# A change to a kernel

A Trainium2 kernel in raw Bass for eight cores. Each change is traced through the code before it is run; then its result is given, and at the end why.

## The inputs

The reference program's inputs, by name, type and shape, before any split over the cores:

~~~text
L0_attn_hidden_states: float32 [8, 512, 128]
L0_attn_Wq: float32 [128, 128]
L0_attn_bq: float32 [128]
L0_attn_Wk: float32 [128, 128]
L0_attn_bk: float32 [128]
L0_attn_Wv: float32 [128, 128]
L0_attn_bv: float32 [128]
L0_attn_Wo: float32 [128, 128]
L0_attn_bo: float32 [128]
L0_attn_dist_emb: float32 [73, 8]
L0_ffn_Win: float32 [128, 64]
L0_ffn_bin_: float32 [64]
L0_ffn_W1: float32 [64, 16]
L0_ffn_b1: float32 [64, 16]
L0_ffn_W2: float32 [64, 16]
L0_ffn_b2: float32 [64]
L0_ffn_Wout: float32 [64, 128]
L0_ffn_bout: float32 [128]
~~~

## The kernel

This version passes the check below.

~~~python
from contextlib import ExitStack
import numpy as np
import concourse.bass as bass
from concourse import mybir
from concourse.bass_utils import run_bass_kernel_spmd
F32 = mybir.dt.float32
F16 = mybir.dt.float16
ALU = mybir.AluOpType
ACT = mybir.ActivationFunctionType
AX_X = mybir.AxisListType.X
NCORES = 8
L, H = 512, 128
NH, D = 16, 8
LEFT, RIGHT = 64, 8
NPOS = LEFT + RIGHT + 1
M, INNER = 64, 16
P = 128
LT = L // P
LN_EPS = 1e-5
SCALE = float(D) ** -0.5
VW = 16
GQ = 16
NPAIR = L // GQ
HG = NH // 2
CH = 64
NCH = L // CH
GC = CH // GQ
BQ = 32
NEXP = NCH * LT
J = 4
NBLK = L // J
CB = CH // J
PARTS = 4
MROW = 3 * 2 * D
RBEG = GQ + RIGHT
RTILE = P
KR, KL = 0, L - RBEG
KW = KL + L
KT0 = RTILE - RBEG
TW = KW - KT0
TL = L - RTILE
YOFF = P + LEFT - J
YL = YOFF + P
YROFF = -J
YR = P + J
YLEN = YL + YR
E_WQ, E_WK, E_ID, E_COL = 0, H, 2 * H, 3 * H
COL_BQ, COL_BK, COL_EL, COL_ER, COL_BIN, COL_B2, COL_BV = range(7)
NCOL = 7
E_M4 = E_COL + NCOL
E_M8 = E_M4 + J
E_TL, E_TR, E_LO, E_NLO = (E_M8 + HG + n for n in range(4))
E_END = E_M8 + HG + 4
L_WV, L_WO, L_WIN, L_WOUT = 0, H, 2 * H, 2 * H + M
L_ROW = L_WOUT + 2 * H
L_W1 = L_ROW + 2 * H
L_B1, L_W2 = L_W1 + INNER, L_W1 + 2 * INNER
L_END = L_W1 + 3 * INNER
Q_BANK, K_BANK = 0, 1
B0 = 3
O_BANK = 7
AHEAD = 7
VSTEP = AHEAD + LT + 1
SUMS, TURN, OUT = range(3)
def events():
    ev = []
    for lt in range(LT):
        done = VSTEP + 2 * LT * lt + LT
        ev += [(done + 1, SUMS, lt), (done + 2, TURN, lt), (done + 3, OUT, lt)]
    return ev
EVENTS = events()
NSTEP = EVENTS[-1][0] + 1
def row_chunk(k):
    if k == NPAIR - 1:
        return NCH - 1
    return k // GC - 1 if k % GC == 0 and GC <= k < NPAIR else None
def ring_banks(k):
    return [0, 1, 2] + ([O_BANK] if k <= VSTEP - 2 else []) + ([B0 + 2, B0 + 3] if k <= AHEAD - 2 else [])
def ring_plan():
    order = [2, 0, O_BANK, 1, B0 + 2, B0 + 3]
    user, plan = {}, {}
    for k in range(NPAIR):
        for who in [("max", 2 * k), ("max", 2 * k + 1)] + ([("row", row_chunk(k))] if row_chunk(k) is not None else []):
            bank = next(b for b in order if b in ring_banks(k))
            plan[who] = bank, user.get(bank)
            user[bank] = who
            order.remove(bank)
            order.append(bank)
    return plan, user
PLAN, _ = ring_plan()
def last_user(banks, before):
    return max(n for (what, n), (bank, _) in PLAN.items() if what == "max" and bank in banks and n < 2 * before)
def in_band(rt, first, n):
    lt = first // P
    if rt == lt:
        return True
    if rt < lt:
        return rt * P + P - 1 > first - LEFT
    return rt * P < first + n - 1 + RIGHT
def build(nc, x, early, late, toep_raw, out):
    q_d = [nc.dram_tensor(f"q_heads_{n}", [2, 4, 2, D, L], F16, kind="Internal").ap() for n in ("hi", "lo")]
    k_d = [nc.dram_tensor(f"keys_{n}", [2, 4, 2 * D, TW], F16, kind="Internal").ap() for n in ("hi", "lo")]
    with ExitStack() as ctx:
        def sb(name, shape, dt=F32):
            return ctx.enter_context(nc.sbuf_tensor(name, shape, dt))
        def pb(name, shape):
            return ctx.enter_context(nc.psum_tensor(name, shape, F32))
        def sem(name):
            return ctx.enter_context(nc.semaphore(name))
        base = sb("base", [P, LT, H])
        ew = sb("ew", [P, E_END])
        lw = sb("lw", [P, L_END])
        traw = sb("traw", [P, YLEN])
        toep = sb("toep", [P, YLEN], F16)
        tlow = sb("tlow", [P, YLEN], F16)
        colc = sb("colc", [P, 5])
        stats = sb("stats", [P, LT, 6])
        mv = sb("mv", [P, LT, 2])
        var = sb("var", [P, LT])
        std = sb("std", [P, LT])
        tmp = sb("tmp", [P, 3, LT])
        rstd = sb("rstd", [P, LT])
        warm = sb("warm", [P, 2])
        xn = sb("xn", [P, LT, H])
        xT = sb("xT", [P, L])
        qnh = sb("qnh", [P, L], F16)
        qnl = sb("qnl", [P, L], F16)
        kh = sb("kh", [P, KW], F16)
        kl = sb("kl", [P, TW], F16)
        bqc = sb("bqc", [P, NH, NBLK], F16)
        bq3 = sb("bq3", [P, NBLK, NH, J], F16)
        m4h = sb("m4h", [P, J], F16)
        qjh = sb("qjh", [P, J, NBLK], F16)
        qjl = sb("qjl", [P, J, NBLK], F16)
        ident16 = sb("ident16", [P, P], F16)
        sel = sb("sel", [P, 2, NH, PARTS, D], F16)
        bd = sb("bd", [P, NPAIR, GQ // J, HG, J], F16)
        kst = sb("kst", [P, 4, TW], F16)
        qbd = sb("qbd", [P, 4, 2, L], F16)
        vrow = sb("vrow", [P, LT, NH, VW])
        prob = sb("prob", [P, 2, LT, P // BQ, NH, BQ])
        osb = sb("osb", [P, L])
        rden = sb("rden", [P, NH])
        onorm = sb("onorm", [P, NH, D])
        oT = sb("oT", [P, P])
        mcol = sb("mcol", [P, NCH, 2, 2, GC // 2], F16)
        mrow = sb("mrow", [GC, 2, 2 * P], F16)
        rows = sb("rows", [P, H])
        s_in = sb("s_in", [P, L // 2])
        relu = sb("relu", [P, INNER, L // 2])
        gT = sb("gT", [P, L // 2])
        ps = pb("ps", [P, 8, L])
        ps_b, ps_o = ps[:, B0:B0 + 4], ps[:, O_BANK]
        ident = ew[:, E_ID:E_ID + P]
        def col(n):
            return ew[:, E_COL + n:E_COL + n + 1]
        d_x, d_early, d_late, d_toep = sem("d_x"), sem("d_early"), sem("d_late"), sem("d_toep")
        d_kst, d_qbd = sem("d_kst"), sem("d_qbd")
        d_q, d_k = ([sem(f"{n}_{x}") for x in ("hi", "lo")] for n in ("d_q", "d_k"))
        c_stats, c_var, c_rstd, c_col, c_xn = sem("c_stats"), sem("c_var"), sem("c_rstd"), sem("c_col"), sem("c_xn")
        t_full, c_xTa, c_xTd = sem("t_full"), sem("c_xTa"), sem("c_xTd")
        q_full, k_full, v_full, s_full, b_sel = sem("q_full"), sem("k_full"), sem("v_full"), sem("s_full"), sem("b_sel")
        c_qn, c_qnl, c_qjl, c_kh, c_kl, c_toep, c_toepl = (sem(n) for n in ("c_qn", "c_qnl", "c_qjl", "c_kh", "c_kl", "c_toep", "c_toepl"))
        c_sel, c_bqc, h_turn, c_id = sem("c_sel"), sem("c_bqc"), sem("h_turn"), sem("c_id")
        c_v, c_s, c_base, c_rows, c_m4 = sem("c_v"), sem("c_s"), sem("c_base"), sem("c_rows"), sem("c_m4")
        c_qj, c_bd, c_qbd0, c_kst0, c_po = sem("c_qj"), sem("c_bd"), sem("c_qbd0"), sem("c_kst0"), sem("c_po")
        c_bq0, c_bqp = sem("c_bq0"), sem("c_bqp")
        a_full, a_free, b_full, e_done = sem("a_full"), sem("a_free"), sem("b_full"), sem("e_done")
        p_done, o_free, s_rec = sem("p_done"), sem("o_free"), sem("s_rec")
        w_full, w_free, o_full, o_ev = sem("w_full"), sem("w_free"), sem("o_full"), sem("o_ev")
        r_full, g_step, d_out = sem("r_full"), sem("g_step"), sem("d_out")
        d_m = [sem("d_m0"), sem("d_m1")]
        NQDMA = 12
        NG = 10
        NBD = 5
        def load_diagonal(eng, a, x):
            for g in range(2):
                for r in range(2):
                    row = 64 * g + 2 * D * a + D * r
                    eng.dma_start(qbd[row:row + D, :, r], q_d[x][g, :, r].rearrange("s d q -> d s q")).then_inc(d_qbd, 16)
        def load_keys(eng, a, x):
            for g in range(2):
                row = 64 * g + 2 * D * a
                eng.dma_start(kst[row:row + 2 * D], k_d[x][g].rearrange("s r k -> r s k")).then_inc(d_kst, 16)
        def spread_head(op, h):
            return op(bd[:, :, :, h].rearrange("p u b j -> p (u b) j"), qnh[:].rearrange("p (b j) -> p b j", j=J), ew[:, E_M8 + h:E_M8 + h + 1], None, ALU.mult)
        with nc.Block() as block:
            @block.sync
            def _(sp):
                sp.dma_start(base[:], x.rearrange("(t p) f -> p t f", p=P)).then_inc(d_x, 16)
                sp.dma_start(traw[:], toep_raw).then_inc(d_toep, 16)
                sp.dma_start(lw[:], late).then_inc(d_late, 16)
                sp.wait_ge(c_qn, 1)
                sp.dma_start(q_d[0].rearrange("g s r d q -> (g s r d) q"), qnh[:]).then_inc(d_q[0], 16)
                sp.wait_ge(c_qnl, 1)
                sp.dma_start(q_d[1].rearrange("g s r d q -> (g s r d) q"), qnl[:]).then_inc(d_q[1], 16)
                sp.wait_ge(d_q[0], 16)
                sp.wait_ge(c_qbd0, 1)
                load_diagonal(sp, 0, 0)
                load_diagonal(sp, 1, 0)
                sp.wait_ge(d_q[1], 16)
                load_diagonal(sp, 2, 1)
                for c in range(NCH):
                    sp.wait_ge(w_free, c + 1)
                    for u in range(2):
                        dst = bass.AP(qbd, MROW * 8 * L + CH * c + 2 * GQ * u, [[64 * 8 * L, 2], [L, HG], [1, 2 * GQ]])
                        src = bass.AP(mrow, (u * 2 + c % 2) * 2 * P, [[2 * 4 * P, 2], [2 * GQ, HG], [1, 2 * GQ]])
                        sp.dma_start(dst, src).then_inc(d_m[c % 2], 16)
                for n in range(LT):
                    sp.wait_ge(o_ev, 3 * n + 3)
                    sp.dma_start(out[n * P:(n + 1) * P], base[:, n]).then_inc(d_out, 16)
                sp.wait_ge(d_out, 16 * LT)
            @block.gpsimd
            def _(pool):
                ones = float(np.array([0x3C003C00], np.uint32).view(np.float32)[0])
                nc.gpsimd.memset(kst[:].rearrange("p s k -> p (s k)").bitcast(F32), ones).then_inc(c_kst0, 1)
                nc.gpsimd.memset(sel[:].rearrange("p x h a d -> p (x h a d)").bitcast(F32), 0.0).then_inc(c_sel, 1)
                nc.gpsimd.memset(qbd[:].rearrange("p s r q -> p (s r q)").bitcast(F32), 0.0).then_inc(c_qbd0, 1)
                pool.wait_ge(d_early, 16)
                nc.gpsimd.tensor_copy(m4h[:], ew[:, E_M4:E_M4 + J]).then_inc(c_m4, 1)
                nc.gpsimd.tensor_copy(ident16[:], ident).then_inc(c_id, 1)
                pool.wait_ge(c_sel, 1)
                for x, a in ((0, 0), (0, 1), (1, 2)):
                    nc.gpsimd.tensor_copy(sel[:, x, :, a], ident.rearrange("p (h d) -> p h d", d=D)).then_inc(c_sel, 1)
                pool.wait_ge(d_late, 16)
                nc.gpsimd.tensor_tensor(rows[:], lw[:, L_ROW:L_ROW + H], lw[:, L_ROW + H:L_ROW + 2 * H], ALU.add).then_inc(c_rows, 1)
                pool.wait_ge(c_m4, 1)
                pool.wait_ge(c_bqc, 4)
                for n in range(1, NCH):
                    for first in (CB * n, CB * n + 8):
                        b = slice(first, first + 8)
                        shape = [P, 8, NH, J]
                        nc.gpsimd.tensor_tensor(bq3[:, b], bqc[:, :, b].rearrange("p h b -> p b h").unsqueeze(3).broadcast_to(shape),
                                                m4h[:].unsqueeze(1).unsqueeze(1).broadcast_to(shape), ALU.mult).then_inc(c_bqp, 1)
                w2 = lw[:, L_W2:L_W2 + INNER].unsqueeze(2).broadcast_to([P, INNER, L // 2])
                n = 0
                for first in (0, INNER // 2):
                    pool.wait_ge(r_full, first + INNER // 2)
                    half = relu[:, first:first + INNER // 2]
                    nc.gpsimd.tensor_tensor(half, half, w2[:, first:first + INNER // 2], ALU.mult).then_inc(g_step, 1)
                    n += 1
                    for m in (4, 2, 1):
                        pool.wait_ge(g_step, n)
                        nc.gpsimd.tensor_tensor(half[:, 0:m], half[:, 0:m], half[:, m:2 * m], ALU.add).then_inc(g_step, 1)
                        n += 1
                    if first == 0:
                        pool.wait_ge(g_step, n)
                        nc.gpsimd.tensor_scalar(relu[:, 0], relu[:, 0], 1.0, col(COL_B2), ALU.mult, ALU.add).then_inc(g_step, 1)
                        n += 1
                pool.wait_ge(g_step, n)
                nc.gpsimd.tensor_tensor(gT[:], relu[:, 0], relu[:, INNER // 2], ALU.add).then_inc(g_step, 1)
                pool.wait_ge(c_xn, LT)
                pool.wait_ge(c_rows, 1)
                nc.gpsimd.tensor_tensor(base[:], base[:], rows[:].unsqueeze(1).broadcast_to([P, LT, H]), ALU.add).then_inc(c_base, 1)
            @block.tensor
            def _(pe):
                def wait_bank(before):
                    if before:
                        what, n = before
                        pe.wait_ge(a_free if what == "max" else w_free, n + 1)
                def max_pair(p):
                    order = []
                    for n, s in enumerate((1, 0)):
                        bank, before = PLAN["max", 2 * p + n]
                        order.append((s, bank))
                        wait_bank(before)
                    if p % GC == 0 and p > 0:
                        pe.wait_ge(c_bqp, 2 * (p // GC))
                    c1 = min(L, GQ * p + RBEG)
                    for k0, k1, off in ((0, c1, KL), (c1, L, KR - RBEG)):
                        if k1 > k0:
                            for s, bank in order[::-1]:
                                rows64 = slice(64 * s, 64 * s + 64)
                                w = bd[rows64, p].rearrange("p b h j -> p (b h j)")
                                nc.tensor.matmul(ps[:, bank, k0:k1], w, kh[rows64, off + k0:off + k1], start=(k0 == 0), stop=True,
                                                 skip_group_check=True, tile_position=(64 * s, 0))
                    for s, bank in order:
                        for b in range(GQ // J):
                            q0 = GQ * p + J * b
                            k0 = max(0, q0 - LEFT)
                            y = k0 - q0 + YOFF
                            m = nc.tensor.matmul(ps[32 * b:32 * b + 32, bank, k0:c1], bq3[:, q0 // J, HG * s:HG * s + HG].rearrange("p h j -> p (h j)"),
                                                 toep[:, y:y + c1 - k0], start=False, stop=True, skip_group_check=True,
                                                 tile_position=(0, 32 * b))
                        m.then_inc(a_full, 1)
                n_turn = [0]
                def exp_unit(i):
                    c, rt = i // LT, i % LT
                    lt = c * CH // P
                    k0 = RTILE * (rt - 1) if rt > lt else TL + P * rt
                    y0 = YL + P * rt + YROFF if rt > lt else P * rt + YOFF
                    if i >= 2:
                        pe.wait_ge(e_done, i - 1)
                    if i == 1:
                        pe.wait_ge(a_free, last_user((B0 + 2, B0 + 3), NPAIR) + 1)
                    if rt == 0:
                        pe.wait_ge(d_m[c % 2], 16 * 2 * (c // 2 + 1))
                    q0, bank = CH * c, 2 * (i % 2)
                    blocks = [q for q in range(q0, q0 + CH, J) if in_band(rt, q, J)]
                    if not blocks:
                        for s in range(4):
                            for g in range(2):
                                rows64 = slice(64 * g, 64 * g + 64)
                                m = nc.tensor.matmul(ps_b[:, bank + g, 2 * CH * s:2 * CH * (s + 1)].rearrange("p (r q) -> p r q", r=2),
                                                     kst[rows64, s, k0:k0 + P], qbd[rows64, s, :, q0:q0 + CH],
                                                     start=(s == 0), stop=True, skip_group_check=True, tile_position=(64 * g, 0))
                    else:
                        banks = [ps_b[:, bank + n].rearrange("p (h q) -> p h q", q=BQ) for n in range(2)]
                        n_turn[0] += 1
                        for turn in range(2):
                            if turn:
                                pe.wait_ge(h_turn, n_turn[0])
                            for s in range(4):
                                for g in range(2):
                                    n = (g + turn) % 2
                                    rows64, h = slice(64 * g, 64 * g + 64), 8 * g + 2 * s
                                    m = nc.tensor.matmul(banks[n][:, h:h + 2], kst[rows64, s, k0:k0 + P], qbd[rows64, s, :, q0 + BQ * n:q0 + BQ * (n + 1)],
                                                         start=(turn == 0 and s == 0), stop=True, skip_group_check=True, tile_position=(64 * g, 0))
                            if not turn:
                                m.then_inc(h_turn, 1)
                            for q in blocks[turn * len(blocks) // 2:(turn + 1) * len(blocks) // 2]:
                                n, at = (q - q0) // BQ, q % BQ
                                m = nc.tensor.matmul(banks[n][:, :, at:at + J], toep[:, y0 - q:y0 - q + P], bq3[:, q // J],
                                                     start=False, stop=True, skip_group_check=True)
                    m.then_inc(b_full, 1)
                def values(lt, rt):
                    if rt == 0:
                        if lt:
                            pe.wait_ge(o_ev, 3 * lt)
                        else:
                            pe.wait_ge(a_free, last_user((O_BANK,), NPAIR) + 1)
                    pe.wait_ge(e_done, LT * (2 * lt + 1) + rt + 1)
                    for h in range(NH):
                        m = nc.tensor.matmul(ps_o[32 * (h % 4):32 * (h % 4) + VW, h // 4 * P:(h // 4 + 1) * P], vrow[:, rt, h],
                                             prob[:, lt % 2, rt, :, h], start=(rt == 0 and h < 4), stop=(rt == LT - 1),
                                             skip_group_check=True, tile_position=(0, 32 * (h % 4)))
                    m.then_inc(p_done, 1)
                def row(c):
                    bank, before = PLAN["row", c]
                    wait_bank(before)
                    pe.wait_ge(a_free, 2 * GC * (c + 1))
                    for n in range(2):
                        m = nc.tensor.matmul(ps[0:GC, bank, n * P:(n + 1) * P], mcol[:, c, n].rearrange("p s u -> p (s u)"), ident16[:],
                                             start=(n == 0), stop=True, skip_group_check=True)
                    m.then_inc(w_full, 1)
                def event(what, i):
                    if what == SUMS:
                        pe.wait_ge(o_free, i + 1)
                        for qd in range(4):
                            m = nc.tensor.transpose(ps_o[:, qd * P:(qd + 1) * P], osb[:, qd * P:(qd + 1) * P], ident)
                    if what == TURN:
                        pe.wait_ge(o_ev, 3 * i + 1)
                        m = nc.tensor.transpose(ps_o[:, 0:P], onorm[:].rearrange("p h d -> p (h d)"), ident)
                    if what == OUT:
                        pe.wait_ge(o_ev, 3 * i + 2)
                        pe.wait_ge(g_step, NG)
                        nc.tensor.matmul(ps_o[:, 0:P], oT[:], lw[:, L_WO:L_WO + H], start=True, stop=False)
                        o = L_WOUT + i // 2 * H
                        m = nc.tensor.matmul(ps_o[:, 0:P], gT[:, i % 2 * P:(i % 2 + 1) * P], lw[:, o:o + H], start=False, stop=True)
                    m.then_inc(o_full, 1)
                pe.wait_ge(d_early, 16)
                for n in range(LT):
                    pe.wait_ge(c_xn, n + 1)
                    nc.tensor.transpose(ps_b[:, n, 0:P], xn[:, n], ident).then_inc(t_full, 1)
                pe.wait_ge(c_xTa, 2)
                pe.wait_ge(c_xTd, 2)
                nc.tensor.matmul(ps[:, Q_BANK], ew[:, E_WQ:E_WQ + H], xT[:], start=True, stop=True).then_inc(q_full, 1)
                nc.tensor.matmul(ps[:, K_BANK], ew[:, E_WK:E_WK + H], xT[:], start=True, stop=True).then_inc(k_full, 1)
                pe.wait_ge(c_sel, 4)
                for x in range(2):
                    if x:
                        pe.wait_ge(c_qjl, 1)
                    else:
                        pe.wait_ge(c_qj, 1)
                    for h in range(NH):
                        for j in range(J):
                            o = h % 4 * NBLK
                            m = nc.tensor.matmul(ps_b[32 * j:32 * j + 32, h // 4, o:o + NBLK],
                                                 sel[:, x, h].rearrange("p a d -> p (a d)"), (qjl if x else qjh)[:, j],
                                                 start=(x == 0 and h % 4 == 0), stop=True, skip_group_check=True, tile_position=(0, 32 * j))
                m.then_inc(b_sel, 1)
                pe.wait_ge(d_late, 16)
                pe.wait_ge(c_po, 2)
                for h in range(2):
                    m = nc.tensor.matmul(ps_o[M * h:M * h + M, 0:L // 2], lw[:, L_WIN:L_WIN + M], xT[:, h * (L // 2):(h + 1) * (L // 2)],
                                         start=True, stop=True)
                m.then_inc(s_full, 1)
                pe.wait_ge(c_bd, 2)
                pe.wait_ge(c_kh, 2)
                pe.wait_ge(c_qjl, 1)
                pe.wait_ge(c_qnl, 1)
                pe.wait_ge(c_toepl, 2)
                pe.wait_ge(c_bq0, 1)
                pe.wait_ge(c_id, 1)
                for k in range(NSTEP):
                    if k == 1:
                        pe.wait_ge(c_bq0, 2)
                        pe.wait_ge(c_s, 1)
                        pe.wait_ge(c_kl, 2)
                    if k == 2:
                        pe.wait_ge(c_bqc, 4)
                    if k < NPAIR:
                        max_pair(k)
                        if row_chunk(k) is not None:
                            row(row_chunk(k))
                    if k == 2:
                        for n in range(LT):
                            m = nc.tensor.matmul(ps_b[:, 0, n * P:(n + 1) * P], xT[:, n * P:(n + 1) * P], lw[:, L_WV:L_WV + H],
                                                 start=(n == 0), stop=True, skip_group_check=True)
                        m.then_inc(v_full, 1)
                    i = k - AHEAD
                    if i == 0:
                        pe.wait_ge(d_kst, 16 * 6)
                        pe.wait_ge(d_qbd, 16 * NQDMA)
                        pe.wait_ge(c_v, 1)
                        pe.wait_ge(c_po, 1)
                    if 0 <= i < NEXP:
                        exp_unit(i)
                    i -= LT + 1
                    if 0 <= i < NEXP and i % (2 * LT) < LT:
                        values(i // (2 * LT), i % (2 * LT))
                    for step, what, i in EVENTS:
                        if step == k:
                            event(what, i)
            @block.vector
            def _(dve):
                def row(c):
                    dve.wait_ge(w_full, c + 1)
                    if c >= 2:
                        dve.wait_ge(d_m[c % 2], 16 * 2 * (c // 2))
                    src = ps[0:GC, PLAN["row", c][0], 0:2 * P]
                    nc.vector.tensor_copy(mrow[:, c % 2].rearrange("m (h x j) -> m x h j", h=HG, j=J),
                                          src.rearrange("m (x h j) -> m x h j", h=HG, j=J)).then_inc(w_free, 1)
                def event(what, i):
                    dve.wait_ge(o_full, 3 * i + 1 + what)
                    if what == SUMS:
                        sums = ps_o.rearrange("p (h i) -> p h i", h=NH)
                        nc.vector.reciprocal(rden[:], sums[:, :, D]).then_inc(s_rec, 1)
                        dve.wait_ge(s_rec, i + 1)
                        nc.vector.tensor_tensor(onorm[:], sums[:, :, 0:D], rden[:].unsqueeze(2).broadcast_to([P, NH, D]), ALU.mult).then_inc(o_ev, 1)
                    if what == TURN:
                        nc.vector.tensor_scalar(oT[:], ps_o[:, 0:P], col(COL_BV), None, ALU.add).then_inc(o_ev, 1)
                    if what == OUT:
                        dve.wait_ge(c_base, 1)
                        nc.vector.tensor_tensor(base[:, i], base[:, i], ps_o[:, 0:P], ALU.add).then_inc(o_ev, 1)
                nc.vector.memset(vrow[:, :, :, D:VW], 1.0).then_inc(c_po, 1)
                nc.vector.memset(ps_o, 0.0).then_inc(c_po, 1)
                dve.wait_ge(d_early, 16)
                for n, e in enumerate((E_TL, E_TR)):
                    nc.vector.tensor_scalar(colc[:, n:n + 1], ew[:, e:e + 1], ew[:, E_NLO:E_NLO + 1], None, ALU.mult).then_inc(c_col, 1)
                nc.vector.scalar_tensor_tensor(out=colc[:, 2:3], in0=col(COL_ER), scalar=col(COL_EL), in1=col(COL_BK),
                                               op0=ALU.subtract, op1=ALU.add).then_inc(c_col, 1)
                dve.wait_ge(d_x, 16)
                for n in range(LT):
                    m = nc.vector.bn_stats(stats[:, n], base[:, n])
                m.then_inc(c_stats, 1)
                dve.wait_ge(c_stats, 1)
                for n in range(LT):
                    m = nc.vector.bn_aggr(mv[:, n], stats[:, n])
                m.then_inc(c_stats, 1)
                dve.wait_ge(c_stats, 2)
                nc.vector.tensor_scalar(var[:], mv[:, :, 1], LN_EPS, None, ALU.add).then_inc(c_var, 1)
                dve.wait_ge(c_var, 2)
                nc.vector.reciprocal(tmp[:, 0], std[:]).then_inc(c_rstd, 1)
                dve.wait_ge(c_rstd, 1)
                nc.vector.scalar_tensor_tensor(out=tmp[:, 1], in0=tmp[:, 0], scalar=-0.5, in1=tmp[:, 0], op0=ALU.mult, op1=ALU.mult).then_inc(c_rstd, 1)
                dve.wait_ge(c_rstd, 2)
                nc.vector.tensor_tensor(tmp[:, 2], tmp[:, 1], var[:], ALU.mult).then_inc(c_rstd, 1)
                dve.wait_ge(c_rstd, 3)
                nc.vector.scalar_tensor_tensor(out=rstd[:], in0=tmp[:, 2], scalar=1.5, in1=tmp[:, 0], op0=ALU.add, op1=ALU.mult).then_inc(c_rstd, 1)
                dve.wait_ge(c_rstd, 4)
                for n in range(LT):
                    nc.vector.tensor_scalar(xn[:, n], base[:, n], mv[:, n, 0:1], rstd[:, n:n + 1], ALU.subtract, ALU.mult).then_inc(c_xn, 1)
                for n in (1, 3):
                    dve.wait_ge(t_full, n + 1)
                    nc.vector.tensor_copy(xT[:, n * P:(n + 1) * P], ps_b[:, n, 0:P]).then_inc(c_xTd, 1)
                dve.wait_ge(c_toep, 2)
                for y0, y1, e in ((0, YL, E_TL), (YL, YLEN, E_TR)):
                    nc.vector.scalar_tensor_tensor(out=toep[:, y0:y1], in0=traw[:, y0:y1], scalar=ew[:, e:e + 1],
                                                   in1=tlow[:, y0:y1], op0=ALU.subtract, op1=ALU.subtract).then_inc(c_toepl, 1)
                dve.wait_ge(c_qn, 1)
                for h in range(NBD):
                    m = spread_head(nc.vector.tensor_scalar, h)
                m.then_inc(c_bd, 1)
                dve.wait_ge(c_qj, 1)
                nc.vector.scalar_tensor_tensor(out=qjl[:], in0=ps[:, Q_BANK].rearrange("p (b j) -> p j b", j=J), scalar=col(COL_BQ), in1=qjh[:],
                                               op0=ALU.add, op1=ALU.subtract).then_inc(c_qjl, 1)
                nc.vector.scalar_tensor_tensor(out=qnl[:], in0=ps[:, Q_BANK], scalar=col(COL_BQ), in1=qnh[:], op0=ALU.add, op1=ALU.subtract).then_inc(c_qnl, 1)
                dve.wait_ge(c_kh, 2)
                nc.vector.scalar_tensor_tensor(out=kl[:, 0:TL], in0=ps[:, K_BANK, RTILE:L], scalar=colc[:, 2:3], in1=kh[:, KT0:KL],
                                               op0=ALU.add, op1=ALU.subtract).then_inc(c_kl, 1)
                dve.wait_ge(b_sel, 1)
                dve.wait_ge(c_m4, 1)
                for u in range(GC):
                    shape = [P, GQ // J, NH, J]
                    b = slice(u * GQ // J, (u + 1) * GQ // J)
                    m = nc.vector.tensor_tensor(bq3[:, b], ps_b.rearrange("p n (h b) -> p b (n h)", h=4)[:, b].unsqueeze(3).broadcast_to(shape),
                                                m4h[:].unsqueeze(1).unsqueeze(1).broadcast_to(shape), ALU.mult)
                    if u == 0:
                        m.then_inc(c_bq0, 1)
                        nc.vector.scalar_tensor_tensor(out=kl[:, TL:TW], in0=ps[:, K_BANK], scalar=col(COL_BK), in1=kh[:, KL:KW],
                                                       op0=ALU.add, op1=ALU.subtract).then_inc(c_kl, 1)
                m.then_inc(c_bq0, 1)
                for k in range(NSTEP):
                    if k < NPAIR:
                        for n, s in enumerate((1, 0)):
                            dve.wait_ge(a_full, 2 * k + n + 1)
                            u = k % GC
                            nc.vector.tensor_reduce(mcol[:, k // GC, u % 2, s, u // 2:u // 2 + 1], ps[:, PLAN["max", 2 * k + n][0]], AX_X, ALU.max,
                                                    negate=True).then_inc(a_free, 1)
                            if row_chunk(k) is not None and n == (k == NPAIR - 1):
                                row(row_chunk(k))
                    for step, what, i in EVENTS:
                        if step == k:
                            event(what, i)
            @block.scalar
            def _(act):
                act.dma_start(ew[:], early).then_inc(d_early, 16)
                act.wait_ge(d_early, 16)
                nc.scalar.activation(warm[:, 0:1], ew[:, E_ID:E_ID + 1], ACT.Sqrt)
                act.wait_ge(c_var, 1)
                nc.scalar.activation(std[:], var[:], ACT.Sqrt).then_inc(c_var, 1)
                nc.scalar.activation(warm[:, 1:2], ew[:, E_ID:E_ID + 1], ACT.Exp)
                act.wait_ge(d_toep, 16)
                act.wait_ge(c_col, 2)
                lo = ew[:, E_LO:E_LO + 1]
                nc.scalar.activation(tlow[:, 0:YL], traw[:, 0:YL], ACT.Identity, bias=colc[:, 0:1], scale=lo).then_inc(c_toep, 1)
                nc.scalar.activation(tlow[:, YL:YLEN], traw[:, YL:YLEN], ACT.Identity, bias=colc[:, 1:2], scale=lo).then_inc(c_toep, 1)
                for n in (0, 2):
                    act.wait_ge(t_full, n + 1)
                    nc.scalar.copy(xT[:, n * P:(n + 1) * P], ps_b[:, n, 0:P]).then_inc(c_xTa, 1)
                act.wait_ge(q_full, 1)
                nc.scalar.activation(qnh[:], ps[:, Q_BANK], ACT.Identity, bias=col(COL_BQ), scale=1.0).then_inc(c_qn, 1)
                nc.scalar.activation(qjh[:], ps[:, Q_BANK].rearrange("p (b j) -> p j b", j=J), ACT.Identity, bias=col(COL_BQ), scale=1.0).then_inc(c_qj, 1)
                act.wait_ge(k_full, 1)
                act.wait_ge(c_col, 3)
                nc.scalar.activation(kh[:, KL:KW], ps[:, K_BANK], ACT.Identity, bias=col(COL_BK), scale=1.0).then_inc(c_kh, 1)
                nc.scalar.activation(kh[:, KR:KL], ps[:, K_BANK, RBEG:L], ACT.Identity, bias=colc[:, 2:3], scale=1.0).then_inc(c_kh, 1)
                act.wait_ge(c_kh, 2)
                act.dma_start(k_d[0].rearrange("g s r k -> (g s r) k"), kh[:, KT0:KW]).then_inc(d_k[0], 16)
                act.wait_ge(c_qn, 1)
                for h in range(NBD, HG):
                    m = nc.scalar.activation(bd[:, :, :, h].rearrange("p u b j -> p (u b) j"), qnh[:].rearrange("p (b j) -> p b j", j=J),
                                             ACT.Copy, scale=ew[:, E_M8 + h:E_M8 + h + 1])
                m.then_inc(c_bd, 1)
                act.wait_ge(s_full, 1)
                nc.scalar.activation(s_in[:], ps_o[:, 0:L // 2], ACT.Identity, bias=col(COL_BIN), scale=1.0).then_inc(c_s, 1)
                act.wait_ge(c_kl, 2)
                act.dma_start(k_d[1].rearrange("g s r k -> (g s r) k"), kl[:]).then_inc(d_k[1], 16)
                act.wait_ge(c_bq0, 2)
                for n in range(4):
                    nc.scalar.copy(bqc[:, 4 * n:4 * n + 4].rearrange("p h b -> p (h b)"), ps_b[:, n]).then_inc(c_bqc, 1)
                act.wait_ge(d_k[0], 16)
                act.wait_ge(c_kst0, 1)
                load_keys(act, 0, 0)
                load_keys(act, 2, 0)
                act.wait_ge(v_full, 1)
                nc.scalar.copy(vrow[:, :, :, 0:D], ps_b[:, 0].rearrange("p (n h d) -> p n h d", n=LT, h=NH)).then_inc(c_v, 1)
                act.wait_ge(d_k[1], 16)
                load_keys(act, 1, 1)
                def mlp_relu(k):
                    nc.scalar.activation(relu[:, k], s_in[:], ACT.Relu, bias=lw[:, L_B1 + k:L_B1 + k + 1],
                                         scale=lw[:, L_W1 + k:L_W1 + k + 1]).then_inc(r_full, 1)
                act.wait_ge(c_s, 1)
                act.wait_ge(d_late, 16)
                for k in range(INNER // 2):
                    mlp_relu(k)
                def take_sums(lt):
                    act.wait_ge(p_done, LT * (lt + 1))
                    if lt:
                        act.wait_ge(o_full, 3 * lt - 2)
                    nc.scalar.copy(osb[:], ps_o).then_inc(o_free, 1)
                for i in range(NEXP):
                    c, rt = i // LT, i % LT
                    lt = c * CH // P
                    act.wait_ge(b_full, i + 1)
                    if lt >= 2:
                        act.wait_ge(p_done, LT * (lt - 2) + rt + 1)
                    q = c % 2 * 2
                    dst = prob[:, lt % 2, rt, q:q + 2]
                    src = ps_b[:, 2 * (i % 2):2 * (i % 2) + 2].rearrange("p n m -> p (n m)")
                    if any(in_band(rt, first, J) for first in range(c * CH, c * CH + CH, J)):
                        dst, src = dst.rearrange("p n h q -> p (n h q)"), src
                    else:
                        dst, src = dst.rearrange("p n h q -> p h n q"), src.rearrange("p (h n q) -> p h n q", n=2, q=BQ)
                    nc.scalar.activation(dst, src, ACT.Exp, scale=SCALE).then_inc(e_done, 1)
                    if i < INNER // 2:
                        mlp_relu(INNER // 2 + i)
                    if i % (2 * LT) == 1 and i > 1:
                        take_sums(i // (2 * LT) - 1)
                take_sums(LT - 1)
def lay_out(a):
    def f(name):
        return np.asarray(a[name])
    emb = f("L0_attn_dist_emb")
    p = np.arange(P)
    part = p // D % PARTS
    low = (part == 1).astype(np.float32)
    early = np.concatenate([
        f("L0_attn_Wq").T, f("L0_attn_Wk").T, np.eye(P, dtype=np.float32),
        f("L0_attn_bq")[:, None], f("L0_attn_bk")[:, None], emb[0][p % D][:, None], emb[NPOS - 1][p % D][:, None],
        f("L0_ffn_bin_")[p % M][:, None], f("L0_ffn_b2")[p % M][:, None],
        f("L0_attn_bv")[:, None], (p[:, None] // 32 == np.arange(J)).astype(np.float32),
        (p[:, None] // D % HG == np.arange(HG)).astype(np.float32),
        np.where(part < 3, emb[0][p % D], 0)[:, None], np.where(part < 3, emb[NPOS - 1][p % D], 0)[:, None],
        low[:, None], -low[:, None]], axis=1)
    wout = np.zeros((P, 2, H), np.float32)
    for h in range(2):
        wout[M * h:M * h + M, h] = f("L0_ffn_Wout")
    rows = [np.broadcast_to(f(n)[None], (P, H)) for n in ("L0_attn_bo", "L0_ffn_bout")]
    inner = [np.concatenate([f(n)] * 2, axis=0) for n in ("L0_ffn_W1", "L0_ffn_b1", "L0_ffn_W2")]
    late = np.concatenate([f("L0_attn_Wv").T, f("L0_attn_Wo").T, f("L0_ffn_Win"), wout.reshape(P, 2 * H), *rows, *inner], axis=1)
    y = np.concatenate([np.arange(YL) - YOFF, np.arange(YR) - YROFF])
    at = np.clip(y[None] - (p // 32)[:, None], -LEFT, RIGHT) + LEFT
    raw = np.where(part[:, None] < 3, emb[at, (p % D)[:, None]], 0).astype(np.float32)
    return {n: np.ascontiguousarray(v) for n, v in (("early", early), ("late", late), ("toep_raw", raw))}
def build_program():
    nc = bass.Bass("TRN2", target_bir_lowering=False)
    shapes = (("x", [L, H]), ("early", [P, E_END]), ("late", [P, L_END]), ("toep_raw", [P, YLEN]))
    ins = [nc.dram_tensor(n, s, F32, kind="ExternalInput").ap() for n, s in shapes]
    build(nc, *ins, nc.dram_tensor("out", [L, H], F32, kind="ExternalOutput").ap())
    return nc
def kernel(**inputs):
    hidden = np.asarray(inputs["L0_attn_hidden_states"])
    weights = lay_out(inputs)
    per_core = [{"x": np.ascontiguousarray(hidden[c]), **weights} for c in range(NCORES)]
    r = run_bass_kernel_spmd(build_program(), per_core, core_ids=list(range(NCORES)))
    return np.stack([r.results[c]["out"] for c in range(NCORES)])
~~~

## The check

Each version is built for the chip and then run in the instruction-level simulator with its race detector on. The run must end, and the outputs must be finite and agree with the reference within bounds. A version can fail by a data race, a semaphore race, a deadlock, NaN or inf, wrong values, a read of memory that it has not written, or a refusal by the build. The simulator fills memory that was never written with NaN and refuses most reads of bytes that still belong to an earlier tile. The race detector takes semaphore waits and drains, with what follows from them, as order. Queue order serves between TensorE's matmuls and transposes, except in the row-tile case below; on another engine it does not order a compute instruction's write after an earlier compute instruction's read, whatever the distance. It also counts as data races, when nothing orders them, two engines on one PSUM bank and 32-partition quadrant, reads included; two matmuls from different row tiles of one tiling mode into one bank and quadrant; and two Pool instructions in which different Q7 cores both read or both write the same 16 partitions, the cores being counted from each operand's start partition. A wait on an engine's compute instruction covers its earlier compute instructions. Most reads of SBUF or PSUM bytes last written under another tensor's name are refused, padding included.

## Change 1, to the kernel above

~~~diff
--- before.py
+++ after.py
@@ -121,6 +121,7 @@
         tmp = sb("tmp", [P, 3, LT])
         rstd = sb("rstd", [P, LT])
         warm = sb("warm", [P, 2])
+        idle = sb("idle", [P, L], F16)
         xn = sb("xn", [P, LT, H])
         xT = sb("xT", [P, L])
         qnh = sb("qnh", [P, L], F16)
@@ -168,6 +169,7 @@
         a_full, a_free, b_full, e_done = sem("a_full"), sem("a_free"), sem("b_full"), sem("e_done")
         p_done, o_free, s_rec = sem("p_done"), sem("o_free"), sem("s_rec")
         w_full, w_free, o_full, o_ev = sem("w_full"), sem("w_free"), sem("o_full"), sem("o_ev")
+        c_idle = sem("c_idle")
         r_full, g_step, d_out = sem("r_full"), sem("g_step"), sem("d_out")
         d_m = [sem("d_m0"), sem("d_m1")]
         NQDMA = 12
@@ -358,6 +360,13 @@
                         o = L_WOUT + i // 2 * H
                         m = nc.tensor.matmul(ps_o[:, 0:P], gT[:, i % 2 * P:(i % 2 + 1) * P], lw[:, o:o + H], start=False, stop=True)
                     m.then_inc(o_full, 1)
+                def keep_busy(n, bank, cols=L):
+                    for _ in range(n):
+                        nc.tensor.matmul(ps[:, bank, 0:cols], idle[:, 0:P], idle[:, 0:cols], start=True, stop=True)
+                pe.wait_ge(c_idle, 1)
+                keep_busy(10, 2)
+                pe.wait_ge(d_x, 16)
+                keep_busy(9, 2)
                 pe.wait_ge(d_early, 16)
                 for n in range(LT):
                     pe.wait_ge(c_xn, n + 1)
@@ -409,6 +418,10 @@
                                                  start=(n == 0), stop=True, skip_group_check=True)
                         m.then_inc(v_full, 1)
                     i = k - AHEAD
+                    if k < AHEAD:
+                        if k == 3:
+                            pe.wait_ge(c_bqc, 4)
+                        keep_busy(2, B0 + 1, L // 2)
                     if i == 0:
                         pe.wait_ge(d_kst, 16 * 6)
                         pe.wait_ge(d_qbd, 16 * NQDMA)
@@ -443,6 +456,7 @@
                     if what == OUT:
                         dve.wait_ge(c_base, 1)
                         nc.vector.tensor_tensor(base[:, i], base[:, i], ps_o[:, 0:P], ALU.add).then_inc(o_ev, 1)
+                nc.vector.memset(idle[:].bitcast(F32), 0.0).then_inc(c_idle, 1)
                 nc.vector.memset(vrow[:, :, :, D:VW], 1.0).then_inc(c_po, 1)
                 nc.vector.memset(ps_o, 0.0).then_inc(c_po, 1)
                 dve.wait_ge(d_early, 16)
~~~

### Trace

1. The hunks, in order.
   - SBUF: new `idle`, [128, 512] fp16, 1,024 bytes per partition.
   - Semaphores: new `c_idle`.
   - TensorE, before the transposes: `keep_busy` is defined. A wait `c_idle` 1 leads to ten matmuls into bank 2, and a wait `d_x` 16 to nine more.
   - TensorE step loop: for k < `AHEAD` (7), two matmuls of 256 columns into bank `B0 + 1` = 4, with a wait on `c_bqc` 4 only at k == 3.
   - VectorE: a `memset` of `idle` through an F32 view, first on the queue, incrementing `c_idle`.

2. `idle` operand and space. The memset covers [128, 256] F32 words, which is all 1,024 bytes, under the name `idle`. The matmuls read `idle[:, 0:P]` (128 columns) and `idle[:, 0:cols]` with cols 512 or 256, all inside it. fp16 against fp16 with fp32 output of 512 columns is exactly one bank, which the Trainium skill gives as the limit for one matmul. Big tensors are `prob` 65,536, `relu`, `bq3` 16,384 each, `bd`, `qbd` 8,192 each; with the rest, the total is near 165 KB, far below the usable space. This closes.

3. Could a read of `idle` precede its write? `pe.wait_ge(c_idle, 1)` precedes the first `keep_busy`, and every later matmul is behind it on the queue. The memset is the only increment of `c_idle`, and it comes before every wait on DVE, so it cannot be blocked. No deadlock and no early read arise.

4. `d_x` has a second waiter now. One DMA on it raises it to 16; both TensorE and VectorE wait for the full 16. No second DMA increments it. Closed.

5. Bank 2 in the prologue: does anyone else touch it? The transposes write `ps_b[:, n, 0:P]`, banks 3 to 6. Q and K use banks 0 and 1. `ps_o`, cleared by DVE, is bank 7. The first user of bank 2 is in `PLAN`: its order starts `[2, 0, O_BANK, 1, ...]`, so `("max", 0)` takes 2, and its first matmuls carry `start=(k0 == 0)`. The new matmuls are full 128-row ones on the same engine, and the first `max_pair` comes after many waits, such as `c_xn`, `c_xTa` and `c_bd`, and after full-array matmuls whose results those depend on. The `start=True` of `max 0` clears the bits and overwrites the zeros. Closed.

6. Bank 4 in the step loop. Its contents before k = 0: the `sel` matmuls write `ps_b[32 * j:32 * j + 32, h // 4, o:o + NBLK]`, where heads 4 to 7 go to `ps_b[:, 1]`, bank 4, 128 columns each. `b_sel` marks the end. The readers are:
   - DVE: for u in 0 to 3 (`GC` = 64 // 16 = 4), `tensor_tensor(bq3[:, b], ps_b.rearrange("p n (h b) -> p b (n h)", h=4)[:, b]...)`, which reads all four banks, bank 4 included. `c_bq0` becomes 1 after u = 0 and 2 after u = 3.
   - ACT: after `act.wait_ge(c_bq0, 2)`, `nc.scalar.copy(bqc[...], ps_b[:, n])` for n in 0 to 3, where n = 1 reads bank 4. `c_bqc` reaches 4 at the end.

7. First trip, k = 0. TensorE's waits before the loop are `c_bd` 2, `c_kh` 2, `c_qjl` 1, `c_qnl` 1, `c_toepl` 2, `c_bq0` 1 and `c_id` 1. `max_pair(0)` uses banks 2 and 0, whose `before` is None, and p = 0 skips the `c_bqp` wait. `row_chunk(0)` is None. Then i = -7, `k < AHEAD` holds, `k == 3` does not, and `keep_busy(2, B0 + 1, L // 2)` writes bank 4, columns 0 to 255, on all 128 partitions.
   Question: does any passed wait imply that DVE's u = 1, 2, 3 and ACT's n = 1 copy are over? `c_bq0` ≥ 1 covers DVE only up to u = 0. On DVE, `c_bd`, `c_qjl`, `c_qnl` and `c_toepl` come earlier still. On ACT, the `c_bd` increment comes before `s_in`, and so before the `bqc` copies. None covers the reads. The write and those reads are unordered.

8. Does it also collide in content? The matmuls are zeros with `start=True`, so columns 0 to 255 of bank 4, heads 4 and 5, would become zero. DVE's later u slices and ACT's `bqc`, from which Pool builds `bq3` for chunks 1 to 7, would then take zeros. So the addresses overlap, beyond the sharing of a bank. The Trainium skill's PSUM page says that TensorE write and VectorE or ScalarE read of one bank and quadrant at once raise a collision and give wrong reads; its rule is to guard them with a semaphore.

9. k = 1. The waits `c_bq0` 2, `c_s` 1 and `c_kl` 2 come first. `c_bq0` 2 closes the DVE reads for this trip. ACT starts its `bqc` copies only after the same `c_bq0` 2, so `c_s` says nothing of them. `max_pair(1)` takes banks 7 and 1, whose earlier PLAN user is None. The `keep_busy` of k = 1 is therefore also unordered with the copy of `ps_b[:, 1]`.

10. k = 2 and later. `if k == 2: pe.wait_ge(c_bqc, 4)` stands at the top of that trip, so the new wait at k == 3 is already satisfied. From k = 2 the ACT reads are finished. The `v_full` matmuls write bank 3, not 4, and ACT's `vrow` copy reads bank 3. `ring_banks` never holds bank 4. At k = 6 the last `keep_busy` runs, and at k = 7 `exp_unit(0)` begins with start at s = 0 on banks 3 and 4, overwriting. Within these trips the suspicion closes.

11. Could the k == 3 wait apply to the earlier trips? It is inside the loop, met after the `keep_busy` calls of k = 0, 1 and 2 have been issued. It orders nothing before itself. The finding of step 7 stands.

12. Weighing. The bank 2 filler, `idle` and `c_idle` are sound. The bank 4 filler at k = 0 races with DVE's `bq3` reads of u = 1 to 3 and with ACT's `bqc` copy, and at k = 1 with that copy again. No semaphore chain orders these, on any schedule, so the race detector should meet it before the values are compared. Wrong values would be the consequence of the same fault, ranked second. The forecast is a data race on PSUM bank 4.

Verdict before the run: it fails with a data race (chance of passing: 2 in 100).

### Result

The version failed with a data race.

~~~text
PsumBankConflict: PSUM bank conflict (core 0): PE WRITE(ps) and the earlier DVE READ(ps) both use PSUM bank 4, partitions 0-31, and nothing orders them: the earlier instruction is DVE instruction #40 and engine PE is only synchronized with DVE instructions through #36.
Prior Instruction I-1819 : DVE TensorTensor out=[dt.float16@bq3_set+768:[[8192, 128], [1, 256]]] in=[dt.float32@ps_set+1548:[[4096, 128], [1, 4], [128, 16], [0, 4]], dt.float16@m4h_set:[[4, 128], [0, 4], [0, 16], [1, 4]]] op=AluOpType.mult  update:S[c_bq0]++1
Current Instruction I-344 :  PE Matmult out=[dt.float32@ps_set+2048:[[4096, 128], [1, 256]]] in=[dt.float16@idle_set:[[512, 128], [1, 256]], dt.float16@idle_set:[[512, 128], [1, 128]]] start_tensor_calc=True stop_tensor_calc=True tile_size=(128, 128) tile_position=(0, 0) 
~~~

## Trying a fix

Step 7 found this. The matmul at `ps_set+2048` writes bank 4; DVE #40 at `bq3_set+768` and `ps_set+1548` is the u = 3 slice, while `c_bq0` 1 covers only #36, u = 0. The fillers at k = 0 and 1 need `c_bqc` 4.

~~~diff
--- before.py
+++ after.py
@@ -420,5 +420,5 @@
                     i = k - AHEAD
                     if k < AHEAD:
-                        if k == 3:
+                        if k == 0:
                             pe.wait_ge(c_bqc, 4)
                         keep_busy(2, B0 + 1, L // 2)
~~~

`c_bqc` 4 follows ACT's copies, which follow `c_bq0` 2, so all reads of bank 4 precede the first filler and every later one. The new risk is a deadlock, but ACT's path to `c_bqc` after its `c_bd` increment needs only `s_full`, `c_kl` 2 and `c_bq0` 2, and DVE's part needs `b_sel` and `c_m4`; all come without TensorE's step loop. `exp_unit(0)` starts afresh in bank 4. Space and counts do not change, so little risk remains. Chance of passing: 94 in 100.

The patched version passed the check.

The run confirms that the patched version passes the simulator's check; it was not run on a chip. The patch cures the fault: `c_bqc` 4 now precedes the first bank 4 filler. All fourteen such matmuls stay. What goes is an overlap: `max_pair(1)` could run beside ACT's `bqc` copies, and is now queued behind them. The `c_bqc` 4 wait at k == 2 becomes redundant.

## Why change 1 failed

The deciding rule, that two engines' accesses to one PSUM bank and quadrant need order, stands in the check and on the Trainium skill's PSUM page. Before the change, TensorE wrote nothing to bank 4 between the head sums and `exp_unit(0)`, which lies behind the `c_bqc` 4 wait at k == 2.

By that page an overlap on the chip gives an error and wrong reads; by the code, zeros can also replace unread sums.

The trace in hindsight. Step 7 decided it, and the message confirms it for DVE at k = 0. The ACT race of steps 7 and 9 was not run on its own; it follows from the printed waits, and the patched version lacks it because `c_bqc` 4 is awaited before the first filler. Step 10's reading of bank 4 in the trips from k = 2 agrees with the pass.

To carry over. When filler matmuls are put into a PSUM bank, list every other engine that still reads or writes that bank in the quadrants the filler touches and check, from the first loop trip, that a wait before the filler covers the last of those accesses, not only the first increment of a shared count.
